# A change to a kernel

A Trainium2 kernel in raw Bass. Each change is traced through the code before it is run; then its result is given, and at the end why.

## The inputs

From the reference program:

~~~python
kernel_name = 'mk_vit_tower_d2_tok_img256_r4_c4d653'
~~~

The reference program's inputs, by name, type and shape:

~~~text
x: float32 [128, 1, 64, 64]
L0_tok_W: float32 [7, 64]
L0_tok_b: float32 [64]
L0_attn_Wk: float32 [64, 64]
L0_attn_bk: float32 [64]
L0_attn_Wq: float32 [64, 64]
L0_attn_bq: float32 [64]
L0_attn_Wv: float32 [64, 64]
L0_attn_bv: float32 [64]
L0_attn_Wr: float32 [64, 64]
L0_attn_br: float32 [64]
L0_ffn_gate_w: float32 [64, 16]
L0_ffn_gate_b: float32 [16]
L0_ffn_w1: float32 [16, 64, 128]
L0_ffn_w2: float32 [16, 64, 128]
L0_ffn_w3: float32 [16, 128, 64]
L1_attn_wqv_w: float32 [1536, 64]
L1_attn_wqv_b: float32 [1536]
L1_attn_wk: float32 [8, 64]
L1_attn_fanin_w: float32 [64, 64]
L1_attn_fanin_b: float32 [64]
L1_ffn_route_id: int32 [64]
L1_ffn_Wi: float32 [128, 64]
L1_ffn_bi: float32 [128]
L1_ffn_Wr: float32 [2, 16, 128, 128]
L1_ffn_br: float32 [2, 16, 128]
L1_ffn_Ws: float32 [2, 1, 128, 128]
L1_ffn_bs: float32 [2, 1, 128]
L1_ffn_Wo: float32 [64, 128]
L1_ffn_bo: float32 [64]
~~~

## The kernel

This version passes the check below. Parts that the changes do not touch are left out, as marked.

~~~python
from contextlib import ExitStack
import numpy as np
import concourse.bass as bass
from concourse import mybir
F32 = mybir.dt.float32
F16 = mybir.dt.float16
I32 = mybir.dt.int32
ALU = mybir.AluOpType
ACT = mybir.ActivationFunctionType
AX = mybir.AxisListType
P = 128
IMGS = 128
S = 64
D = 64
PAIRS = IMGS // 2
HEADS = 8
EXPERTS = 16
HID = 128
EPS = 1e-5
# ... lines 20 to 27 stand in the diff
KA = 96
QK = HEADS * D
def haar_rows(n):
    lo, hi = np.zeros((n // 2, n)), np.zeros((n // 2, n))
    for k in range(n // 2):
        lo[k, 2 * k] = lo[k, 2 * k + 1] = hi[k, 2 * k] = np.sqrt(0.5)
        hi[k, 2 * k + 1] = -np.sqrt(0.5)
    return lo, hi
def resize_rows(n, to=8):
    scale = n / to
    centre = (np.arange(to) + 0.5) * scale - 0.5
    w = np.maximum(0.0, 1.0 - np.abs(centre[:, None] - np.arange(n)[None, :]) / scale)
    return w / w.sum(1, keepdims=True)
def wavelet_operators():
    l1, h1 = haar_rows(64)
    l2, h2 = haar_rows(32)
    return np.stack([resize_rows(16) @ l2 @ l1, resize_rows(16) @ h2 @ l1, resize_rows(32) @ l1, resize_rows(32) @ h1])
MAPS = [(0, 0), (1, 0), (0, 1), (1, 1), (3, 2), (2, 3), (3, 3)]
def constants():
    ops = wavelet_operators()
    rows = np.zeros((2, 64, 4, 2, 8))
    for b in range(2):
        rows[b, :, :, b, :] = ops.transpose(2, 0, 1)
    cols = np.zeros((7, 2, 8, 2, 64))
    for m, (row, col) in enumerate(MAPS):
        cols[m, row % 2, :, row // 2] = ops[col]
    pick = np.zeros((4, 32, 8, 32, 4))
    for g in range(8):
        for x in range(4):
            for y in range(32):
                pick[0, 8 * x + g, g, y, x] = 1.0
                pick[1, 8 * x + g, g, y, x] = 1.0 / LO_SCALE
                pick[2, y, g, y, x] = -1.0
                pick[3, y, g, y, x] = -1.0 / LO_SCALE
    row_of = np.zeros((4, 32, 2, 4, 2))
    for m in range(4):
        for b in range(2):
            for a in range(2):
                row_of[m, 2 * b + a, b, m, a] = 1.0
    same_head = np.kron(np.eye(16), np.ones((8, 8)))
    rank = np.broadcast_to(EXPERTS - np.arange(EXPERTS), (P, EXPERTS))
    return {
        "c_rows": rows.reshape(P, 64).astype(np.float32),
        "c_cols": cols.reshape(7, 2 * 8 * P).astype(np.float32),
        "c_pick": pick.reshape(P, 8 * P).astype(np.float16),
        "c_row": row_of.reshape(P, 2 * HEADS).astype(np.float32),
        "c_head": same_head.astype(np.float32),
        "c_ident": np.eye(P, dtype=np.float32),
        "c_rank": np.ascontiguousarray(rank).astype(np.float32),
    }
def build(nc, a, out, scratch):
    with ExitStack() as ctx:
        def sb(name, shape, dt=F32):
# ... lines 81 to 102 left out
        absd0 = sb("absd0", [P, NA * 1024])
# ... lines 104 to 110 left out
        absd1 = sb("absd1", [P, NA * 1024])
# ... lines 112 to 139 left out
        xTq = sb("xTq", [KA, P])
        qk = sb("qk", [P, 2, 2, QK], F16)
        blocks = sb("blocks", [P, 2, 2, 2, QK], F16)
# ... lines 143 to 186 left out
        absd = [t[:, 0:NP * 1024].rearrange("p (n w) -> p n w", w=D) for t in (absd0, absd1)]
        abse = [t[:, NP * 1024:NA * 1024].rearrange("p (m n) -> p m n", m=4) for t in (absd0, absd1)]
# ... lines 189 to 201 left out
        X = {n: sem("d_" + n) for n in (
            "xs", "wk_in", "consts", "xT_ps", "xT_sb", "xTq", "q_ps", "k_ps", "qlo_ps", "klo_ps", "half", "tb0", "tb1",
            "diffD", "diffA", "red", "abs", "tree", "pooled", "e_ps", "esum", "et_ps", "etaken", "spread0", "spread1", "exp", "zr", "attk", "attq_ps", "attq",
# ... lines 205 to 292 left out
        def _(sp):
# ... lines 294 to 298 left out
            for b in range(2):
                at = slice(64 * b, 64 * b + 64)
                sp.dma_start(wk_bd[at, at], a["wk0_t"]).then_inc(attn_in, 16)
                sp.dma_start(wqv_bd[at, 0, at], a["wq0_t"]).then_inc(attn_in, 16)
                sp.dma_start(wqv_bd[at, 1, at], a["wv0_t"]).then_inc(attn_in, 16)
                sp.dma_start(wr_bd[at, at], a["wr0_t"]).then_inc(attn_in, 16)
                sp.dma_start(bk2[at, :], a["L0_attn_bk"].unsqueeze(1)).then_inc(attn_in, 16)
                sp.dma_start(br2[at, :], a["L0_attn_br"].unsqueeze(1)).then_inc(attn_in, 16)
                sp.dma_start(bqv[:, 0, b, :], a["L0_attn_bq"].partition_broadcast(P)).then_inc(attn_in, 16)
                sp.dma_start(bqv[:, 1, b, :], a["L0_attn_bv"].partition_broadcast(P)).then_inc(attn_in, 16)
            rows = scratch.rearrange("(u m c) d -> u m (c d)", u=8, m=P)
            for u in range(8):
                sp.wait_ge(tok_sb, u + 1)
                sp.dma_start(rows[u], tok_rows[:, u, :]).then_inc(tok_out, 16)
            sp.wait_ge(tok_out, 16 * 8)
            sp.dma_start(h[:], scratch.rearrange("(n m) d -> m n d", m=P)).then_inc(h_in, 16)
            sp.wait_ge(rowed_ps, 4)
            for n, w in enumerate(("L0_ffn_w1", "L0_ffn_w2")):
                for b in range(2):
                    sp.dma_start(w12_f[64 * b:64 * b + 64, n, :, :], a[w].rearrange("e d n -> d e n")).then_inc(w12_in, 16)
            sp.wait_ge(pads, PADS)
            sp.dma_start(w3[:], a["L0_ffn_w3"].rearrange("e n o -> n e o")).then_inc(moe_in, 16)
            sp.dma_start(gate[0:D, :], a["L0_ffn_gate_w"]).then_inc(moe_in, 16)
            sp.dma_start(gate[D:D + 1, :], a["L0_ffn_gate_b"].unsqueeze(0)).then_inc(moe_in, 16)
            sp.dma_start(rank[:], a["c_rank"]).then_inc(moe_in, 16)
            sp.dma_start(row_of[:], a["c_row"]).then_inc(l1_in, 16)
            sp.dma_start(pick[:].rearrange("p a b -> p (a b)"), a["c_pick"]).then_inc(moe_in, 16)
            sp.dma_start(wqv[0:D, :], a["wqv_t"]).then_inc(l1_in, 16)
            sp.dma_start(wqv[D:D + 1, :], a["L1_attn_wqv_b"].unsqueeze(0)).then_inc(l1_in, 16)
            sp.dma_start(fan[0:D, :], a["fanin_t"]).then_inc(l1_in, 16)
            sp.dma_start(fan[D:D + 1, :], a["L1_attn_fanin_b"].unsqueeze(0)).then_inc(l1_in, 16)
            sp.dma_start(route[:], a["L1_ffn_route_id"].unsqueeze(0)).then_inc(l1_in, 16)
            sp.dma_start(wi[0:D, :], a["wi_t"]).then_inc(mlp_in, 16)
            sp.dma_start(wi[D:D + 1, :], a["L1_ffn_bi"].unsqueeze(0)).then_inc(mlp_in, 16)
            sp.wait_ge(w12_ready, 2)
            sp.dma_start(wc, a["wrb_t"]).then_inc(mlp_in, 16)
            sp.dma_start(ws[:], a["wsb_t"]).then_inc(mlp_in, 16)
            sp.dma_start(wo[:], a["wo_t"]).then_inc(mlp_in, 16)
            sp.dma_start(bo[:], a["L1_ffn_bo"].partition_broadcast(P)).then_inc(mlp_in, 16)
            def spread_gates(g, b, first):
                sp.wait_ge(C["gT"], g + 1)
                for k in range(8):
                    if not (first and k < 4):
                        sp.wait_ge(C["yw"], 8 * g + k - 3)
                    sp.dma_start(gB[0:64, k % 4, :],
                                 gT[2 * k:P:EXPERTS, b, :].unsqueeze(1).to_broadcast([8, 8, 512])).then_inc(C[f"gb{k % 4}"], 16)
            for b in range(2):
                spread_gates(b, b, b == 0)
            with sp.Fori(1, G4 // 2) as i:
                for b in range(2):
                    spread_gates(2 * i + b, b, False)
            sp.wait_ge(C["sum"], G4)
            sp.wait_ge(xn_ready[2], 1)
# ... lines 352 to 358 stand in the diff
                            sp.wait_ge(X["half"], 4 * p + 2 * kind + part + 1)
                        for half in range(2):
                            src = qk[64 * b + 32 * half:64 * b + 32 * half + 32, kind, part, :]
                            to = slice(64 * kind + 32 * part, 64 * kind + 32 * part + 32)
                            dst = blocks[to, b, :, half, :] if kind == 0 else blocks[to, b, half, :, :]
                            sp.dma_start(dst, src.unsqueeze(1).to_broadcast([32, 2, QK])).then_inc(X[f"tb{b}"], 16)
            def spread(p, odd, b, j, first):
                if j == 0:
                    sp.wait_ge(X["red"], ND * (2 * p + b) + 8)
                else:
                    sp.wait_ge(X["red"], ND * (2 * p + b + 1))
                    sp.wait_ge(X["pooled"], 2 * p + b + 1)
                    sp.wait_ge(X["etaken"], p + 1)
                if not first:
                    sp.wait_ge(X["exp"], p)
                sp.dma_start(attn[64 * b + 32 * j:64 * b + 32 * j + 32, 0:S, :].rearrange("p s h -> p (s h)"),
                             score[:, odd, b, P * j:P * j + P]).then_inc(X[f"spread{b}"], 16)
            def load_pair(at):
                sp.dma_start(xs1[:, 0:D].unsqueeze(1), xn[:, at, :]).then_inc(X["xs"], 16)
            def pair(q, odd, at, following):
                fill_blocks(q, 1, at == 0)
                if at >= 1:
                    for j in range(2):
                        for b in range(2):
                            spread(q - 1, 1 - odd, b, j, at == 1)
                fill_blocks(q + 1, 0, False)
                load_pair(following)
            load_pair(slice(0, 1))
            fill_blocks(0, 0, True)
            load_pair(slice(1, 2))
            for q in range(4):
                pair(q, q % 2, q, slice(q + 2, q + 3))
            with sp.Fori(2, PAIRS // 2) as i:
                for odd in range(2):
                    pair(2 * i + odd, odd, 4, bass.ds(2 * i + odd + 2, 1))
            for j in range(2):
                for b in range(2):
                    spread(PAIRS - 1, 1, b, j, False)
            sp.wait_ge(X["tb0"], FILL * (PAIRS + 1))
            sp.wait_ge(X["xs"], 16 * (PAIRS + 2))
            for g in range(G4):
                sp.wait_ge(M["fin"], g + 1)
                sp.dma_start(out.rearrange("(p b) s d -> (b s) p d", b=2)[:, 4 * g:4 * g + 4, :],
                             h[:, 4 * g:4 * g + 4, :]).then_inc(M["out"], 16)
            sp.wait_ge(M["out"], 16 * G4)
        @block.tensor
        def _(pe):
            pe.wait_ge(tok_in, 16 * 4)
            for o in range(2):
                for c in range(8):
                    mm = pe.matmul(ps[6 + o][:, 64 * c:64 * c + 64], c_cols[:, o, c, :], tok_w[:], start=True, stop=True)
                mm.then_inc(mapw_ps, 1)
            def rows_of(u):
# ... lines 412 to 581 left out
                pe.transpose(ps[7][:, 0:P], xs1[:], ident[:]).then_inc(X["xT_ps"], 1)
            def queries(p, at):
                pe.wait_ge(X["xTq"], 2 * p + 2)
                if at >= 1:
                    pe.wait_ge(X["vf"], p - 1)
                pe.matmul(ps[6], xTq[:], wqv[:, 0:QK], start=True, stop=True).then_inc(X["q_ps"], 1)
            def keys(p, odd):
                pe.wait_ge(X["half"], 4 * p + 2)
                pe.matmul(ps[6], xT1[:, odd, :], wk_diag[:].rearrange("p h d -> p (h d)"), start=True, stop=True).then_inc(X["k_ps"], 1)
            def low(p, odd, kind):
                pe.wait_ge(X["half"], 4 * p + 2 * kind + 1)
                pe.matmul(ps[6], neg_eye[:], qk[:, kind, 0, :], start=False, stop=True, skip_group_check=True).then_inc(X["klo_ps" if kind else "qlo_ps"], 1)
            def values_b(p, odd, at):
                pe.wait_ge(X["half"], 4 * (p + 2))
                if at >= 3:
                    pe.wait_ge(X["attq"], p - 1)
                pe.matmul(ps[6], xT1[:, odd, :], wqv[:, 2 * QK:3 * QK], start=True, stop=True).then_inc(X["vb_ps"], 1)
            def values_f(p, odd):
                pe.wait_ge(X["vb"], p + 1)
                for image in range(2):
                    for half in range(2):
                        w = wqv[:, QK:2 * QK].rearrange("k (n o d) -> k n o d", o=2, d=D)[:, :, half, :]
                        mm = pe.matmul(ps[6][64 * half:64 * half + 64, 256 * image:256 * image + 256],
                                       xT1[:, odd, 64 * image:64 * image + 64], w, start=True, stop=True)
                mm.then_inc(X["vf_ps"], 1)
            def turn_attn(p):
                pe.wait_ge(X["attk"], p + 1)
                pe.wait_ge(X["half"], 4 * (p + 4))
                for n in range(4):
                    mm = pe.transpose(ps[6][:, P * n:P * n + P], attk[:, 2 * n:2 * n + 2, :].rearrange("p h s -> p (h s)"), ident[:])
                mm.then_inc(X["attq_ps"], 1)
            def attend(p, odd, part):
                if part == 0:
                    pe.wait_ge(X["etaken"], p + 2)
                    pe.wait_ge(X["attq"], p + 1)
                    pe.wait_ge(X["xTq"], 2 * p + 8)
                attend_part(p, odd, part)
            def attend_part(p, odd, part):
                if part == 0:
                    for n in range(4):
                        for image in range(2):
                            at = slice(64 * image, 64 * image + 64)
                            pe.matmul(ps[7][at, P:P + D], attq[:, n, at], vf[:, odd, image, n, :], start=(n == 0), stop=False)
                    return
                for n in range(4 * part - 4, 4 * part):
                    for image in range(2):
                        at = slice(64 * image, 64 * image + 64)
                        mm = pe.matmul(ps[7][at, P:P + D], attk[at, n, :], vb[at, odd, n, :], start=False, stop=(n == HEADS - 1))
                if part == 2:
                    mm.then_inc(X["o_ps"], 1)
            def turn_y(p):
                pe.wait_ge(X["y"], p + 1)
                pe.transpose(ps[7][:, 256:256 + P], osb[:, 1, :, :].rearrange("p a d -> p (a d)"), ident[:]).then_inc(X["yT_ps"], 1)
# ... lines 635 to 641 stand in the diff
                for m in range(4):
                    for b in range(2):
                        mm = pe.matmul(ps[7][32 * m:32 * m + 32, 0:2 * P], pair_ones[:, b, :], abse[b][:, m, :],
                                       start=(b == 0), stop=(b == 1))
                mm.then_inc(X["e_ps"], 1)
            def turn_e(p):
                pe.wait_ge(X["esum"], p + 1)
                for g in range(2):
                    mm = pe.matmul(ps[7][:, 256 + 16 * g:272 + 16 * g], esum[:, P * g:P * g + P], row_of[:], start=True, stop=True)
                mm.then_inc(X["et_ps"], 1)
            def image(q, b, at, extra):
# ... lines 653 to 659 stand in the diff
                        unit, bank, done = 2 * d, 2 * (d % 2), "diffD"
                        d += 1
                    else:
                        for n in range(2):
                            if not (at == 0 and b == 0 and u == 0):
                                pe.wait_ge(X["abs"], 2 * NA * s + 2 * u + n - 1)
                            if path == "A":
                                unit = 2 * (ND + u) + n
                                mm = pe.matmul(ps[4 + n], pick[:, unit % 8, :], blocks[:, b, unit // 16, unit // 8 % 2, :],
                                               start=True, stop=True)
                            else:
                                for m in range(2):
                                    mm = pe.matmul(ps[4 + n][:, 256 * m:256 * m + 256],
                                                   blocks[:, b, 1, 1, P * (2 * n + m):P * (2 * n + m) + P],
                                                   pick[:, 6:8, :].rearrange("p a b -> p (a b)"), start=True, stop=True)
                            mm.then_inc(X["diffA"], 1)
                        u += 1
                        extra(b, k)
                        continue
                    for n in range(2):
                        mm = pe.matmul(ps[bank + n], pick[:, unit % 8 + n, :], blocks[:, b, unit // 16, unit // 8 % 2, :],
                                       start=True, stop=True)
                    mm.then_inc(X[done], 1)
                    extra(b, k)
# ... lines 684 to 717 stand in the diff
            queries(0, 0)
            low(0, 0, 0)
            keys(0, 0)
            low(0, 0, 1)
            for q in range(4):
                pair(q, q % 2, q)
            with pe.Fori(2, PAIRS // 2) as i:
                for odd in range(2):
                    pair(2 * i + odd, odd, 4)
            last = PAIRS - 1
            values_b(last, 1, 4)
            turn_y(last - 2)
# ... lines 730 to 736 stand in the diff
                pe.wait_ge(X["attk"], p + 1)
                pe.wait_ge(X["vf"], PAIRS)
                for n in range(4):
                    mm = pe.transpose(ps[6][:, P * n:P * n + P], attk[:, 2 * n:2 * n + 2, :].rearrange("p h s -> p (h s)"), ident[:])
                mm.then_inc(X["attq_ps"], 1)
            def last_attend(p, odd):
                pe.wait_ge(X["sum"], p)
                pe.wait_ge(X["attq"], p + 1)
                for part in range(3):
                    attend_part(p, odd, part)
            def mlp_turn(g):
                pe.wait_ge(xn_ready[3], g // PARTS + 1)
                if g:
                    pe.wait_ge(M["xT"], g)
                for j in range(4):
                    m = 1 if j else 2
                    mm = pe.transpose(ps[0][0:D * m, P * j:P * j + P],
                                      xn[:, 4 * g + j:4 * g + j + m, :].rearrange("p n d -> p (n d)"), ident[:])
                mm.then_inc(M["xT_ps"], 1)
            def mlp_first(g):
                pe.wait_ge(M["xT"], g + 1)
                if g:
                    pe.wait_ge(M["h0"], g)
                pe.matmul(ps[1], wi[:], xT5[:, g % 2, :], start=True, stop=True).then_inc(M["h0_ps"], 1)
            def mlp_layer(g, l):
                pe.wait_ge(M[f"h{l}"], (1, 4)[l] * (g + 1))
                pe.wait_ge(M["selp"], g + 1)
                pe.wait_ge(M["seld"], g + 1)
                if g:
                    pe.wait_ge(M[f"h{l + 1}"], 4 * g)
                for j in range(4):
                    mm = pe.matmul(ps[2 + l][:, P * j:P * j + P], wsel[g % 3][:, l, j, 0:HID],
                                   hm[:, l, g % 2, P * j:P * j + P], start=True, stop=True)
                mm.then_inc(M[f"h{l + 1}_ps"], 1)
            def mlp_out(g):
                pe.wait_ge(M["h2"], 4 * (g + 1))
                if g:
                    pe.wait_ge(M["fin"], g)
                for j in range(4):
                    mm = pe.matmul(ps[4][:, D * j:D * j + D], hm[:, 2, g % 2, P * j:P * j + P], wo[:], start=True, stop=True)
                mm.then_inc(M["o_ps"], 1)
            last_turn(last - 1)
            last_attend(last - 1, 0)
            turn_y(last - 1)
            fan_in(last - 1)
            last_turn(last)
            pe.wait_ge(mlp_in, MLP_IN)
            for i in range(G4 + 4):
                if i < G4:
                    mlp_turn(i)
                if 1 <= i < G4 + 1:
                    mlp_first(i - 1)
                if 2 <= i < G4 + 2:
# ... lines 790 to 801 left out
        def _(act):
# ... lines 803 to 900 left out
            def prepare_x(p, odd):
                act.wait_ge(X["xT_ps"], p + 1)
                nc.scalar.copy(xT1[0:D, odd, :], ps[7][0:D, 0:P]).then_inc(X["xT_sb"], 1)
                for image in range(2):
                    at = slice(64 * image, 64 * image + 64)
                    nc.scalar.copy(xTq[0:D, at].rearrange("d (i x t) -> d x i t", i=2, x=4),
                                   ps[7][0:D, at].rearrange("d (x i t) -> d x i t", x=4, i=2)).then_inc(X["xTq"], 1)
            def high_q(p, first):
                act.wait_ge(X["q_ps"], p + 1)
                if not first:
                    act.wait_ge(X["tb0"], FILL * p)
                    act.wait_ge(X["tb1"], FILL * p)
                nc.scalar.activation(qk[:, 0, 0, :], ps[6], ACT.Copy, scale=1.0 / LO_SCALE).then_inc(X["half"], 1)
            def high_k(p):
                act.wait_ge(X["k_ps"], p + 1)
                nc.scalar.activation(qk[:, 1, 0, :], ps[6], ACT.Copy, scale=1.0 / LO_SCALE).then_inc(X["half"], 1)
            def low(p, kind):
                act.wait_ge(X["klo_ps" if kind else "qlo_ps"], p + 1)
                nc.scalar.copy(qk[:, kind, 1, :], ps[6]).then_inc(X["half"], 1)
            def values_b(p, odd, first):
                act.wait_ge(X["vb_ps"], p + 1)
                if not first:
                    act.wait_ge(X["o_ps"], p - 1)
                nc.scalar.copy(vb[:, odd].rearrange("p h d -> p (h d)"), ps[6]).then_inc(X["vb"], 1)
            def values_f(p, odd):
                act.wait_ge(X["vf_ps"], p + 1)
                nc.scalar.copy(vf[:, odd].rearrange("p i n d -> p (i n d)"), ps[6]).then_inc(X["vf"], 1)
            def absolute(s, odd, u, q, first):
                for n in range(2):
                    act.wait_ge(X["diffA"], 2 * NA * s + 2 * u + n + 1)
                    if u == 0 and n == 0 and not first:
                        act.wait_ge(X["pooled"], s - 1)
                    if u == NP and n == 0 and not first:
                        act.wait_ge(X["e_ps"], q)
                    if u < NP:
                        nc.scalar.activation(absd[odd][:, 16 * u + 8 * n:16 * u + 8 * n + 8, :],
                                             ps[4 + n].rearrange("p (h w) -> p h w", w=D), ACT.Abs).then_inc(X["abs"], 1)
                    else:
                        nc.scalar.activation(abse[odd][:, 2 * n:2 * n + 2, :].rearrange("p m n -> p (m n)"), ps[4 + n],
                                             ACT.Abs).then_inc(X["abs"], 1)
            def copy_e(p):
                act.wait_ge(X["e_ps"], p + 1)
                act.wait_ge(X["et_ps"], p)
                nc.scalar.copy(esum[:], ps[7][:, 0:2 * P]).then_inc(X["esum"], 1)
            def take_e(p, odd, at):
                act.wait_ge(X["et_ps"], p + 1)
                if at >= 2:
                    for b in range(2):
                        act.wait_ge(X[f"spread{b}"], SPREAD * (p - 1))
                nc.scalar.copy(score[:, odd, :, 240:256].rearrange("p b (g h) -> p g b h", g=2),
                               ps[7][:, 256:288].rearrange("p (g b h) -> p g b h", g=2, b=2)).then_inc(X["etaken"], 1)
            def exponentials(p, part, first):
                if part == 0:
                    act.wait_ge(X["spread0"], SPREAD * (p + 1))
                    act.wait_ge(X["spread1"], SPREAD * (p + 1))
                    if not first:
                        act.wait_ge(X["attk"], p)
                        act.wait_ge(X["zr"], p)
                for n in range(2 * part, 2 * part + 2):
                    op = nc.scalar.activation(expd[:, n, :], attn[:, :, n], ACT.Exp, scale=-(float(D) ** -0.5),
                                              accum_out=zst[:, 0, n:n + 1])
                if part == 3:
                    op.then_inc(X["exp"], 1)
            def turned_attn(p):
                act.wait_ge(X["attq_ps"], p + 1)
                nc.scalar.copy(attq[:].rearrange("p a b -> p (a b)"), ps[6]).then_inc(X["attq"], 1)
            def gate_o(p):
                act.wait_ge(X["o_ps"], p + 1)
                nc.scalar.activation(osb[:, 0, 0, :], ps[7][:, P:P + D], ACT.Tanh, scale=0.851).then_inc(X["tanh"], 1)
            def turned_y(p):
                act.wait_ge(X["yT_ps"], p + 1)
# ... lines 972 to 1017 stand in the diff
            low(0, 0)
            high_k(0)
            low(0, 1)
            for q in range(4):
                pair(q, q % 2, q)
            with act.Fori(2, PAIRS // 2) as i:
                for odd in range(2):
                    pair(2 * i + odd, odd, 4)
            last = PAIRS - 1
            values_b(last, 1, False)
            turned_y(last - 2)
            values_f(last, 1)
            copy_e(last)
            take_e(last, 1, 4)
            def root(c):
                act.wait_ge(ln_step[3], 11 * c + 6)
                at = slice(PAIRS // PARTS * c, PAIRS // PARTS * (c + 1))
                nc.scalar.activation(stat[:, 3, at], stat[:, 2, at], ACT.Sqrt).then_inc(ln_sd[3], 1)
            def mlp_turned(g):
                act.wait_ge(M["xT_ps"], g + 1)
                nc.scalar.copy(xT5[0:D, g % 2, :], ps[0][0:D, :]).then_inc(M["xT"], 1)
            def mlp_first(g):
                act.wait_ge(M["h0_ps"], g + 1)
                nc.scalar.activation(hm[:, 0, g % 2, :], ps[1], ACT.Relu).then_inc(M["h0"], 1)
            def mlp_layer(g, l):
                act.wait_ge(M[f"h{l + 1}_ps"], g + 1)
                if l and g >= 2:
                    act.wait_ge(M["o_ps"], g - 1)
                for j in range(4):
                    nc.scalar.activation(hm[:, l + 1, g % 2, P * j:P * j + P], ps[2 + l][:, P * j:P * j + P], ACT.Relu,
                                         bias=wsel[g % 3][:, l, j, HID:HID + 1]).then_inc(M[f"h{l + 1}"], 1)
            turned_attn(last - 1)
            gate_o(last - 1)
            turned_y(last - 1)
            for part in range(4):
                exponentials(last, part, False)
            root(0)
            turned_attn(last)
            for i in range(G4 + 3):
                if i % 4 == 2 and i // 4 + 1 < PARTS:
                    root(i // 4 + 1)
                if i < G4:
                    mlp_turned(i)
                if 1 <= i < G4 + 1:
                    mlp_first(i - 1)
                if 2 <= i < G4 + 2:
                    mlp_layer(i - 2, 0)
                if i >= 3:
                    mlp_layer(i - 3, 1)
                if i == 0:
                    gate_o(last)
                if i == 1:
                    turned_y(last)
        @block.vector
        def _(dve):
# ... lines 1073 to 1078 left out
            for t in (xT4[D:KA, :], xT1[D:KA], xTq[D:KA, :], yT[D:KA, :], gate[D:KA, :], wqv[D:KA, :], fan[D:KA, :], wi[D:KA, :], xT5[D:KA]):
                dve.memset(t, 0.0).then_inc(pads, 1)
            dve.wait_ge(pads, 14)
            for t in (xT4[D:D + 1, :], xT1[D:D + 1], xTq[D:D + 1, :], yT[D:D + 1, :], xT5[D:D + 1]):
# ... lines 1083 to 1242 left out
                    if not (at == 0 and k == 0):
                        weigh(g if k else g - 1, b if k else 1 - b, (k - 1) % 8, at if k else at - 1)
                    if k == 0:
                        low_x(g + 1, 1 - b)
                    if k == 2:
                        gates = gating(g + 1, 1 - b)
                        next(gates)
                    if k == 3 and at >= 1:
                        add_up(g - 1, last)
                    if k == 7:
                        for _ in gates:
                            pass
            low_x(0, 0)
            for _ in gating(0, 0):
                pass
            for b in range(2):
                moe_group(b, b, slice(4 * b - 4, 4 * b), b)
            with dve.Fori(1, G4 // 2) as i:
                for b in range(2):
                    moe_group(2 * i + b, b, bass.ds(8 * i + 4 * b - 4, 4), 2)
            weigh(G4 - 1, 1, 7, 2)
            add_up(G4 - 1, slice(4 * G4 - 4, 4 * G4))
            dve.wait_ge(C["sum"], G4)
            layernorm_dve(dve, 2)
            dve.memset(wk_diag[D:KA], 0.0)
            dve.tensor_scalar(neg_eye[:], ident[:], -LO_SCALE, None, ALU.mult).then_inc(X["consts"], 1)
            dve.wait_ge(l1_in, L1_IN)
            dve.tensor_scalar(wqv[:, 0:QK], wqv[:, 0:QK], LO_SCALE, None, ALU.mult).then_inc(X["consts"], 1)
            dve.wait_ge(X["wk_in"], 16)
            dve.scalar_tensor_tensor(out=wk_diag[0:D], in0=wk_b, scalar=LO_SCALE,
                                     in1=ident[0:D, 0:D].unsqueeze(1).to_broadcast([D, HEADS, D]),
                                     op0=ALU.mult, op1=ALU.mult).then_inc(X["consts"], 1)
            def reciprocals(p):
                dve.wait_ge(X["exp"], p + 1)
                dve.wait_ge(X["attk"], p)
                dve.reciprocal(zst[:, 1, :], zst[:, 0, :]).then_inc(X["zr"], 1)
            def gated(p):
                dve.wait_ge(X["tanh"], p + 1)
                dve.wait_ge(X["o_ps"], p + 1)
                dve.scalar_tensor_tensor(out=osb[:, 1, 0, :], in0=osb[:, 0, 0, :], scalar=1.0, in1=ps[7][:, P:P + D],
                                         op0=ALU.add, op1=ALU.mult).then_inc(X["y"], 1)
            def finish(p, slot):
                dve.wait_ge(X["fan_ps"], p + 1)
                dve.tensor_tensor(h[:, slot, :], ps[7][:, 192:256].unsqueeze(1), h[:, slot, :], ALU.add).then_inc(X["sum"], 1)
            def reduce(s, odd, b, d):
                dve.wait_ge(X["diffD"], ND * s + d + 1)
                bank = 2 * (d % 2)
                dve.tensor_reduce(score[:, odd, b, 16 * d:16 * d + 16],
                                  pp[:, bank:bank + 2, :].rearrange("p n (h w) -> p (n h) w", w=D), AX.X, ALU.add,
                                  apply_absolute_value=True).then_inc(X["red"], 1)
            def pair(q, odd, slot, at):
                for b in range(2):
                    if at >= 2:
# ... lines 1296 to 1305 stand in the diff
            for q in range(4):
                pair(q, q % 2, slice(q - 3, q - 2), q)
            with dve.Fori(2, PAIRS // 2) as i:
                for odd in range(2):
                    pair(2 * i + odd, odd, bass.ds(2 * i + odd - 3, 1), 4)
            last = PAIRS - 1
            reciprocals(last - 1)
            finish(last - 2, slice(last - 2, last - 1))
            dve.wait_ge(X["pooled"], 2 * last + 1)
            dve.wait_ge(X["abs"], 2 * NA * (2 * last + 1) + 2 * NP)
            dve.tensor_reduce(score[:, 1, 1, 16 * ND:16 * ND + 16 * NP], absd[1], AX.X, ALU.add).then_inc(X["pooled"], 1)
            def add_output(g):
                dve.wait_ge(M["o_ps"], g + 1)
                dve.wait_ge(M["hb"], g // PARTS + 1)
                hg = h[:, 4 * g:4 * g + 4, :]
                dve.tensor_tensor(hg, ps[4][:, 0:4 * D].rearrange("p (n d) -> p n d", d=D), hg, ALU.add).then_inc(M["fin"], 1)
            dve.wait_ge(wc_ready, 4)
            norm = layernorm_part(dve, 0)
            next(norm)
            gated(last - 1)
            next(norm)
            select_weights(dve, 0, (3,), "seld")
            reciprocals(last)
            next(norm)
            finish(last - 1, slice(last - 1, last))
            next(norm)
            select_weights(dve, 1, (3,), "seld")
            gated(last)
            for i in range(G4 + 4):
                if 3 <= i < G4 + 1:
                    select_weights(dve, i - 1, (3,), "seld")
                if i >= 4:
                    add_output(i - 4)
                if i < 4 * (PARTS - 1):
                    if i % 4 == 0:
                        norm = layernorm_part(dve, i // 4 + 1)
                    next(norm)
                if i == 1:
                    finish(last, slice(last, last + 1))
        @block.gpsimd
        def _(pool):
            def linear_q(g, step, stat, op, done):
                pool.wait_ge(B[step], g + 1)
                qq = qv[g % 2][:, :, 0, :].rearrange("p u (n k) -> p u n k", k=8)
                nc.gpsimd.tensor_tensor(qq, qq, qst[:, g % 2, stat].unsqueeze(3).to_broadcast([P, 4, 16, 8]), op).then_inc(B[done], 1)
            for g in range(G8):
                linear_q(g, "qmax", 0, ALU.subtract, "qcen")
                linear_q(g, "qrec", 2, ALU.mult, "qnorm")
            def load_x(g, at, first):
                if not first:
                    pool.wait_ge(C["xT_ps"], g)
                nc.gpsimd.tensor_copy(xs4[:].rearrange("p (n d) -> p n d", d=D), xn[:, at, :]).then_inc(C["xs"], 1)
            def moe_group(g, b, following):
# ... lines 1359 to 1383 left out
            def batch(s, p, odd, b, at):
                x = absd[b]
                pool.wait_ge(X["abs"], 2 * NA * s + 2 * NP)
                for m, w in enumerate((32, 16, 8, 4, 2)):
# ... lines 1388 to 1393 left out
                nc.gpsimd.tensor_tensor(score[:, odd, b, 16 * ND:16 * ND + 16 * NP].unsqueeze(2), x[:, :, 0:1], x[:, :, 1:2],
# ... lines 1395 to 1448 left out
~~~

## The check

Each version is built for the chip and then run in the instruction-level simulator with its race detector on. The run must end, and the outputs must be finite and agree with the reference within bounds. A version can fail by a data race, a semaphore race, a deadlock, NaN or inf, wrong values, a read of memory that it has not written, or a refusal by the build. The simulator fills memory that was never written with NaN and refuses most reads of bytes that still belong to an earlier tile.

## Change 1, to the kernel above

~~~diff
--- before.py
+++ after.py
@@ -20,8 +20,8 @@
 G4 = PAIRS // 4
 PARTS = 4
 G8 = PAIRS // 8
-ORDER = "DADDADDADDADADED"
-ND, NP = ORDER.count("D"), ORDER.count("A")
+ORDERS = ("DADADADDADDDADDE", "DDADADDADADDADDE")
+ND, NP = ORDERS[0].count("D"), ORDERS[0].count("A")
 NA = NP + 1
 W_SCALE = 64.0
 LO_SCALE = 2048.0
@@ -352,7 +352,7 @@
             sp.dma_start(wk_b, a["L1_attn_wk"].partition_broadcast(D)).then_inc(X["wk_in"], 16)
             def fill_blocks(p, b, first):
                 if not first:
-                    sp.wait_ge(X["diffD"], ND * (2 * (p - 1) + b + 1))
+                    sp.wait_ge(X["diffA"], 2 * NA * (2 * (p - 1) + b + 1))
                 for kind in range(2):
                     for part in range(2):
                         if b == 0:
@@ -635,7 +635,9 @@
             def fan_in(p):
                 pe.wait_ge(X["yT"], p + 1)
                 pe.matmul(ps[7][:, 192:256], yT[:], fan[:], start=True, stop=True).then_inc(X["fan_ps"], 1)
-            def sum_e(p, first):
+            def sum_e(p, first, ahead=True):
+                if ahead:
+                    pe.wait_ge(X["xTq"], 2 * p + 6)
                 pe.wait_ge(X["abs"], 4 * NA * (p + 1))
                 if not first:
                     pe.wait_ge(X["etaken"], p)
@@ -653,7 +655,7 @@
                 s = 2 * q + b
                 d = u = 0
                 pe.wait_ge(X[f"tb{b}"], FILL * (q + 1))
-                for k, path in enumerate(ORDER):
+                for k, path in enumerate(ORDERS[b]):
                     if path == "D":
                         if not (at == 0 and b == 0 and d < 2):
                             pe.wait_ge(X["red"], ND * s + d - 1)
@@ -684,34 +686,37 @@
             def pair(q, odd, at):
                 def extra(b, k):
                     if b == 0:
-                        if k == 0 and at >= 1:
-                            values_b(q - 1, 1 - odd, at)
-                        if k == 1 and at >= 3:
+                        if k == 4 and at >= 3:
                             turn_y(q - 3)
-                        if k == 4 and at >= 3:
+                        if k == 6 and at >= 3:
                             fan_in(q - 3)
-                        if k == 5 and at >= 1:
+                        if k == 7 and at >= 1:
                             values_f(q - 1, 1 - odd)
                         if k == 8:
                             turn(q + 1, at)
-                        if k == 10:
+                        if k == 10 and at >= 1:
+                            sum_e(q - 1, at == 1)
+                        if k == 12:
                             queries(q + 1, at)
-                        if k == 11 and at >= 1:
-                            sum_e(q - 1, at == 1)
-                        if k == 13 and at >= 1:
-                            turn_e(q - 1)
-                        if k == 12:
+                        if k == 15:
                             low(q + 1, 1 - odd, 0)
-                        if k == 14:
-                            keys(q + 1, 1 - odd)
+                            if at >= 1:
+                                turn_e(q - 1)
                     else:
                         if k == 0:
+                            keys(q + 1, 1 - odd)
+                        if k == 3:
                             low(q + 1, 1 - odd, 1)
                         if at >= 2:
-                            if k == 5:
+                            if k == 7:
                                 turn_attn(q - 2)
-                            if 7 <= k < 10:
-                                attend(q - 2, odd, k - 7)
+                            if k == 10:
+                                attend(q - 2, odd, 0)
+                                attend(q - 2, odd, 1)
+                            if k == 11:
+                                attend(q - 2, odd, 2)
+                if at >= 1:
+                    values_b(q - 1, 1 - odd, at)
                 for b in range(2):
                     image(q, b, at, extra)
             turn(0, 0)
@@ -730,7 +735,7 @@
             values_f(last, 1)
             fan_in(last - 2)
             pe.wait_ge(X["sum"], last - 1)
-            sum_e(last, False)
+            sum_e(last, False, False)
             turn_e(last)
             pe.wait_ge(X["etaken"], PAIRS)
             def last_turn(p):
@@ -972,46 +977,43 @@
                 nc.scalar.activation(yT[0:D, :], ps[7][0:D, 256:256 + P], ACT.Copy, scale=0.5).then_inc(X["yT"], 1)
             def pair(q, odd, at):
                 s, first = 2 * q, at == 0
-                absolute(s, 0, 0, q, first)
                 if at >= 1:
                     values_b(q - 1, 1 - odd, at < 3)
+                absolute(s, 0, 0, q, first)
+                absolute(s, 0, 1, q, first)
                 if at >= 3:
                     turned_y(q - 3)
-                absolute(s, 0, 1, q, first)
+                absolute(s, 0, 2, q, first)
                 if at >= 1:
                     values_f(q - 1, 1 - odd)
-                absolute(s, 0, 2, q, first)
                 prepare_x(q + 1, 1 - odd)
                 absolute(s, 0, 3, q, first)
-                high_q(q + 1, False)
                 if at >= 1:
                     copy_e(q - 1)
                 absolute(s, 0, 4, q, first)
+                high_q(q + 1, False)
                 low(q + 1, 0)
+                absolute(s, 0, 5, q, first)
                 if at >= 1:
                     take_e(q - 1, 1 - odd, at - 1)
-                absolute(s, 0, 5, q, first)
+                high_k(q + 1)
                 s += 1
-                high_k(q + 1)
-                low(q + 1, 1)
                 absolute(s, 1, 0, q, first)
                 absolute(s, 1, 1, q, first)
+                low(q + 1, 1)
+                absolute(s, 1, 2, q, first)
                 if at >= 2:
                     turned_attn(q - 2)
-                absolute(s, 1, 2, q, first)
+                absolute(s, 1, 3, q, first)
                 if at >= 1:
-                    exponentials(q - 1, 0, at == 1)
-                absolute(s, 1, 3, q, first)
+                    for part in range(3):
+                        exponentials(q - 1, part, at == 1)
                 if at >= 2:
                     gate_o(q - 2)
-                if at >= 1:
-                    exponentials(q - 1, 1, at == 1)
                 absolute(s, 1, 4, q, first)
                 if at >= 1:
-                    exponentials(q - 1, 2, at == 1)
+                    exponentials(q - 1, 3, at == 1)
                 absolute(s, 1, 5, q, first)
-                if at >= 1:
-                    exponentials(q - 1, 3, at == 1)
             act.wait_ge(pads, PADS)
             prepare_x(0, 0)
             high_q(0, True)
@@ -1296,10 +1298,11 @@
                         dve.wait_ge(X[f"spread{b}"], SPREAD * (q - 1))
                     for d in range(ND):
                         reduce(2 * q + b, odd, b, d)
-                        if b == 0 and d == 0 and at >= 2:
-                            reciprocals(q - 2)
-                        if b == 0 and d == 3 and at >= 3:
-                            finish(q - 3, slot)
+                        if b == 0 and d == 3:
+                            if at >= 3:
+                                finish(q - 3, slot)
+                            if at >= 2:
+                                reciprocals(q - 2)
                         if b == 1 and d == 7 and at >= 2:
                             gated(q - 2)
             dve.wait_ge(X["hx"], 1)
~~~

### Trace

1. Hunks, in order.
 - `ORDER` becomes `ORDERS`, one string per image. `ND`, `NP` come from `ORDERS[0]`.
 - SP `fill_blocks` waits on `diffA` instead of `diffD` before rewriting `blocks[:, b]`.
 - PE `sum_e` gains a wait `xTq >= 2p+6`, switched off in the tail call.
 - `image` walks `ORDERS[b]`: banks 0-3 for D, banks 4-5 for A and E.
 - PE `pair` moves the side work on `ps[6]` and `ps[7]`.
 - The tail `sum_e` passes `False`.
 - ACT `pair` moves its side work among the `absolute` calls.
 - DVE moves `reciprocals` from d=0 to d=3, after `finish`.

2. Counts. Both strings are read as 16 letters with D=10, A=5 and a final E, so ND=10, NP=5, NA=6 as before. In image 0, A is at k=1,3,5,8,12 and E at 15. In image 1, A is at 2,4,7,9,12 and E at 15. Units come from `2 * d` and `2 * (ND + u) + n`, so score columns and `pick` rows do not depend on the interleaving. E still uses `blocks[:, b, 1, 1, ...]`. The `k == 15` branch is reached because the A/E arm calls `extra(b, k)` before `continue`.

3. `fill_blocks`. Does `diffA >= 2 * NA * (2 * (p - 1) + b + 1)` cover every reader? Each image gives 5*2+2 = 12 = 2*NA increments. For p=1, b=0 the value is 12, the last E matmul of image 0. E is last in both strings, and the Trainium skill's TensorE page says MATMULs complete in program order, so all D reads are finished too. The old `diffD` wait would have missed E's reads. For p=q, b=1 it asks 12*2q, the end of image 1 of pair q-1. Closed.

4. Banks 0-5. D waits `red >= ND*s+d-1`, the reduce two D steps back on the same bank pair. A waits `abs >= 12s+2u+n-1`. For u=0, n=0 that is 12s-1, exactly the previous image's E n=0 read. E needs 12s+9 and 12s+10, both from u=4. These are independent of k. Closed.

5. `ps[6]` in pair q (middle trip q=10).
 - `values_b(9)` waits `half >= 44`, pair 10's four halves, and `attq >= 8`, which `turned_attn(7)` in pair 9 supplies.
 - `values_f(9)` at k=7 waits `vb >= 10`.
 - `queries(11)` at k=12 waits `vf >= 10`.
 - `low(11,.,0)` at k=15 waits `half >= 45`.
 - `keys(11)` at image 1, k=0 waits `half >= 46`, and its `low` at k=3 waits 47.
 - `turn_attn(8)` at k=7 waits `half >= 48`.
 No other `ps[6]` matmul with start falls between queries/low or keys/low, so the accumulation bits survive. Closed.

6. `ps[7]` as one bank, pair q.
 - `turn_y(q-3)` waits `y >= q-2`; `gated` itself waited `tanh`, so both readers of the old output are done.
 - `fan_in` waits `yT`.
 - `turn(q+1)` stays at k=8; its leading waits are left out. Its place after `fan_in` is kept, and it remains before `sum_e`.
 - `sum_e(q-1)` now precedes `queries`, whose `xTq >= 2q+4` formerly covered the `prepare_x` read. The new wait gives 2(q-1)+6 = 2q+4, the same value. First use q=1: 6, met by `prepare_x(2)`. Last looped use q=63: 130, met by `prepare_x(64)`.
 - `turn_e` waits `esum`.
 - `attend` waits `etaken >= q` and `xTq >= 2q+4`.
 In the tail `sum_e(63)` would ask 132, which never comes, hence `ahead=False`; there `pe.wait_ge(X["sum"], last - 1)` and `etaken` guard it.

7. At q=2 there is no `turn_y`. Does `turn(3)` overlap `take_e(0)`? `take_e(0)` precedes `high_k(2)` on ACT, and PE's `values_b(1)` waited `half >= 12`, above that increment. ACT is strict FIFO, and the increment is on a later ACT instruction that itself follows the read. Closed.

8. PE against ACT, image 0, for a cycle. ACT takes `values_b`, abs 0, abs 1 (k=3), `turned_y` (k=4), abs 2 (k=5), `values_f` (7), `prepare_x` (8), abs 3 (8), `copy_e` (10), abs 4 (12), `high_q` (12), `low` (15), abs 5, `take_e`, `high_k`. ACT's `low` comes before abs 5, while PE issues `low` after E. E needs only abs 4, so PE passes. `turn_e` needs `copy_e`, already earlier. abs 5 needs `e_ps >= q`, from k=10. Closed.

9. Image 1: abs 0 (k=2), abs 1 (k=4), `low` (k=3), abs 2 (7), `turned_attn` (7), abs 3 (9), exponentials 0-2, `gate_o` (k=11), abs 4 (12), exponential 3, abs 5. Exponentials wait both spreads of q-1. SP issues these after `fill_blocks(q,1)`, needing `etaken >= q` and `exp >= q-1`, both earlier on ACT. `high_q(q+1)` needs `tb1 >= FILL*(q+1)`, supplied before the spreads. No loop.

10. DVE. `finish(q-3)` after d=3 (k=6) waits for `fan_in` at k=6. Can PE get there? A u=2 at k=5 needs abs u=1 only, and d=4 (k=7) comes after `fan_in`. Yes. `gated(q-2)` after d=7 (image 1, k=11) waits for the k=11 attend, already reachable; d=8 comes later. Closed.

11. `reciprocals(q-2)` is later. `turn_attn(q-2)` in image 1 and `exponentials(q-1, 0)` need its products. Up to d=3, PE needs abs u=0, hence `pooled >= 2q-1`. This would hang only if the pool engine placed the `attk` work of q-2 before `batch(2q-2)`. That order is left out, so it cannot be judged. The printed waits show no cycle.

12. SBUF reuse.
 - `xT1[1-odd]` is rewritten after `turn(q+1)` at k=8, behind `values_f` at k=7 in PE order.
 - `vb`, `vf` and `attq` are covered by `o_ps >= q-2` in ACT `values_b`.
 - `score` 240:256 is covered by `SPREAD * (p - 1)`, with at-1 making the guard begin at q=3, when parity first repeats.
 - `zst` and `expd` are covered by `zr` and `attk`.
 - `abse` is covered by `e_ps >= q`.
 All closed.

13. Weighing. No fault is found in the printed lines. The riskiest access is `sum_e` overwriting columns of `ps[7]` that `prepare_x` reads, now ahead of `queries`. It is closed by `pe.wait_ge(X["xTq"], 2 * p + 6)`. The residual risk is a deadlock through the unseen pool order. The forecast is a pass.

Verdict before the run: it passes the check (chance of passing: 80 in 100).

### Result

The version passed the check. It also gave the right result on a Trainium2 chip.

## Why change 1 passed

A near version failed with a data race:

~~~text
RaceCondition: Single-core race (core 0)
WRITE(blocks) without proper synchronization with prior op READ(blocks) which is PE instruction #1986, but this WRITE is only synchronized with PE instructions through #1985. The current op is SDMA packets on HWDGE queue of SP (qSPDynamicHW) engines 0,1,2,3,4,5,6,7,8,9,10,11,12,13,14,15 (#200 on engine 0).
Prior Instruction I-1976 :  PE Matmult wait:S[d_abs]>=9 out=[dt.float32@pp_set+2048:[[4096, 128], [1, 256]]] in=[dt.float16@pick_set+768:[[1024, 128], [1, 256]], dt.float16@blocks_set+1536:[[4096, 128], [1, 128]]] start_tensor_calc=True stop_tensor_calc=True tile_size=(128, 128) tile_position=(0, 0) 
[cut]
~~~

From that version to this one:

~~~diff
--- before.py
+++ after.py
@@ -353,5 +353,5 @@
             def fill_blocks(p, b, first):
                 if not first:
-                    sp.wait_ge(X["diffD"], ND * (2 * (p - 1) + b + 1))
+                    sp.wait_ge(X["diffA"], 2 * NA * (2 * (p - 1) + b + 1))
                 for kind in range(2):
                     for part in range(2):
~~~

The place most open to a break is SP's refill of `blocks[:, b]`. Both new orders end in "DE", while the old `ORDER` ended in "ED". In the old kernel the last D matmul followed E on PE, so `diffD` reaching its last value also covered E's reads. The Trainium skill's TensorE page states that MATMULs complete in program order.

With E last, `ND * (2 * (p - 1) + b + 1)` is 10 for p=1, b=0. That is met by the last D, before the E matmuls that still read `blocks[:, b, 1, 1, ...]`. The near version kept that wait. Its message says the DMA write is synchronised only through PE instruction #1985, while #1986 reads `blocks`. The printed prior matmul waits `S[d_abs]>=9`, has a 256-column output and a `blocks` operand of 128 columns. That is the first E matmul of image 0 of pair 0, since 2*5+0-1 = 9.

The passing line waits `diffA` for `2 * NA * (2 * (p - 1) + b + 1)`. For the same trip this is 12: ten increments from five A units and two from E. The twelfth follows E's last matmul, and in-order completion covers every earlier D read. The deciding rule is the message's ordering requirement between read and write, with the order inside PE from the skill page.

The trace in hindsight. The forecast was right. Step 3 decided it: it recounted 12 increments per image, placed E last in both strings, and stated that the old `diffD` wait "would have missed E's reads", which the near run confirms. Steps 6 and 11 rested in part on left-out lines, the leading waits of `turn` and the pool engine's order around `attk`. The pass settles step 11's doubt about a hang for this program: neither the simulator nor the chip run hung.

To carry over. When a change reorders matmuls that signal different semaphores, check that the waits guarding reuse of their shared input cannot be met before a matmul at or after the last reader in the new PE order has completed, for every order string used.
